# A change to a kernel

A Trainium2 kernel in Tile for eight cores. Each change is traced through the code before it is run; then its result is given, and at the end why.

## The inputs

From the reference program:

~~~python
kernel_name = 'mk_adaln_d1_jaxref_r8_cfa9b4'
~~~

The reference program's inputs, by name, type and shape, before any split over the cores:

~~~text
L0_attn_x: bfloat16 [16, 256, 128]
L0_attn_w_qkv: bfloat16 [128, 3072]
L0_attn_w_o: bfloat16 [1024, 128]
L0_attn_log_p: bfloat16 [16, 1, 1]
L0_attn_log_a: bfloat16 [16, 1, 1]
L0_attn_w1: bfloat16 [32, 32]
L0_attn_b1: bfloat16 [32]
L0_attn_w2: bfloat16 [32, 16]
L0_attn_b2: bfloat16 [16]
L0_ffn_gate_w: bfloat16 [8, 128]
L0_ffn_lb_bias: bfloat16 [8]
L0_ffn_expert_gate_w: bfloat16 [8, 64, 128]
L0_ffn_expert_up_w: bfloat16 [8, 64, 128]
L0_ffn_expert_down_w: bfloat16 [8, 128, 64]
L0_ffn_shared_gate_w: bfloat16 [128, 128]
L0_ffn_shared_up_w: bfloat16 [128, 128]
L0_ffn_shared_down_w: bfloat16 [128, 128]
L0_c: bfloat16 [16, 128]
L0_wmod: bfloat16 [128, 768]
~~~

## The kernel

This version passes the check below.

~~~python
import ml_dtypes
import numpy as np
import concourse.bass as bass
from concourse import mybir
F32 = mybir.dt.float32
BF = mybir.dt.bfloat16
HF = mybir.dt.float16
A = mybir.ActivationFunctionType
OP = mybir.AluOpType
AX = mybir.AxisListType
PSUM = bass.MemoryType.PSUM
BIG = 1e30
def input_shard_spec():
    m = ("core_a", "core_b", "hbm")
    return {"L0_attn_x": (m, None, None), "L0_c": (m, None)}
def _tables():
    d = np.arange(64)
    inv = 1.0 / 10000.0 ** (np.arange(0, 64, 2, dtype=np.float32) / 64.0)
    ang = np.arange(256, dtype=np.float32)[None, :] * inv[d % 32][:, None].astype(np.float32)
    cos, sin = np.cos(ang), np.sin(ang)
    sin = np.where((d < 32)[:, None], -sin, sin)
    cos, sin = np.tile(cos, (2, 1)), np.tile(sin, (2, 1))
    p = np.arange(128)
    m = np.arange(256)
    dist8 = np.abs(p[:, None] % 8 + 248 - m[None, :])
    future = np.where(m[None, :] - 248 > p[:, None] % 8, -BIG, 0.0)
    dist4 = np.abs(p[:, None] % 4 + 252 - np.arange(260)[None, :])
    cf = np.concatenate([dist8, future, dist4], 1).astype(np.float32)
    ident = np.eye(128)
    e8 = (p[:, None] == p[None, :] // 8) * 1.0
    e4 = (p[:, None] == np.arange(64)[None, :] // 4) * 1.0
    f4 = (p[:, None] == p[None, :] // 4) * 1.0
    mask8 = (p[:, None] % 8 == np.arange(8)[None, :]) * 1.0
    mask2 = np.concatenate([(p[:, None] % 4 + 4 * h == np.arange(8)[None, :]) * 1.0 for h in range(2)], 1)
    mask4 = (p[:, None] % 4 == np.arange(4)[None, :]) * 1.0
    cb = np.concatenate([ident, cos * 0.125, cos, sin * 0.125, sin, e8, e4, f4, mask8, mask2, mask4], 1)
    ex1 = (np.arange(8)[:, None] == np.arange(512)[None, :] // 64) * 1.0
    exn = np.where(np.arange(8)[:, None] == np.arange(512)[None, :] // 64, -BIG, 0.0)
    return cf, cb.astype(np.float16), np.concatenate([exn, ex1], 1).astype(ml_dtypes.bfloat16)
def kernel(tc, ins, outs):
    nc = tc.nc
    x, c = ins["L0_attn_x"], ins["L0_c"]
    cf_np, cb_np, exn_np = _tables()
    cf_d = nc.inline_tensor(cf_np, name="tab_f")
    cb_d = nc.inline_tensor(cb_np, name="tab_b")
    exn_d = nc.inline_tensor(exn_np, name="tab_x")
    out = outs[0]
    with (
        tc.tile_pool(name="one", bufs=1) as one,
        tc.tile_pool(name="two", bufs=2) as two,
        tc.tile_pool(name="pS", bufs=3, space=PSUM) as pS,
        tc.tile_pool(name="pH", bufs=3, space=PSUM) as pH,
        tc.tile_pool(name="pM", bufs=2, space=PSUM) as pM,
        tc.manual_schedule(engines={mybir.EngineType.Activation}),
    ):
        def misc(dt=F32, n=512):
            return pM.tile([128, n], dt, name="misc", tag="misc")
        def hbank():
            return pH.tile([128, 512], F32, name="hb", tag="hb")
        def sbank():
            return pS.tile([128, 512], F32, name="S", tag="S")
        nc.scalar.preload_act_table_set("natural_log_exp_and_others")
        xs = one.tile([128, 2, 2, 128], BF, name="xs")
        wqkv = one.tile([128, 3072], BF, name="wqkv")
        cT = one.tile([128, 2], BF, name="cT")
        wmod = one.tile([128, 768], BF, name="wmod")
        cbt = one.tile([128, cb_np.shape[1]], HF, name="cbt")
        cft = one.tile([128, cf_np.shape[1]], F32, name="cft")
        prm = one.tile([16, 3], BF, name="prm")
        w1a = one.tile([16, 32], BF, name="w1a")
        w1b = one.tile([16, 32], BF, name="w1b")
        w2 = one.tile([32, 16], BF, name="w2")
        b1t = one.tile([128, 32], BF, name="b1t")
        nc.sync.dma_start(out=xs[:].rearrange("p b k h -> p (b k) h"), in_=x[:, :, :].flatten_outer_dims().rearrange("(n p) h -> p n h", p=128))
        nc.scalar.dma_start(out=cT[:], in_=c[:, :].rearrange("b h -> h b"))
        nc.sync.dma_start(out=cbt[:], in_=cb_d[:, :])
        nc.scalar.dma_start(out=wqkv[:, 1024:2048], in_=ins["L0_attn_w_qkv"][:, 1024:2048])
        nc.sync.dma_start(out=wmod[:], in_=ins["L0_wmod"][:, :])
        nc.scalar.dma_start(out=wqkv[:, 0:1024], in_=ins["L0_attn_w_qkv"][:, 0:1024])
        nc.sync.dma_start(out=prm[:, 0:1], in_=ins["L0_attn_log_p"][:, 0, :])
        nc.sync.dma_start(out=prm[:, 1:2], in_=ins["L0_attn_log_a"][:, 0, :])
        nc.sync.dma_start(out=prm[:, 2:3], in_=ins["L0_attn_b2"][:].unsqueeze(1))
        nc.sync.dma_start(out=w1a[:], in_=ins["L0_attn_w1"][0:16, :])
        nc.sync.dma_start(out=w1b[:], in_=ins["L0_attn_w1"][16:32, :])
        nc.sync.dma_start(out=w2[:], in_=ins["L0_attn_w2"][:, :])
        nc.sync.dma_start(out=cft[:], in_=cf_d[:, :])
        nc.sync.dma_start(out=b1t[64:65, :], in_=ins["L0_attn_b1"][:].unsqueeze(0))
        nc.sync.dma_start(out=wqkv[:, 2048:3072], in_=ins["L0_attn_w_qkv"][:, 2048:3072])
        wo = one.tile([128, 8, 128], BF, name="wo")
        nc.sync.dma_start(out=wo[:], in_=ins["L0_attn_w_o"][:, :].rearrange("(k p) h -> p k h", p=128))
        wg = one.tile([128, 5, 128], BF, name="wg")
        wu = one.tile([128, 5, 128], BF, name="wu")
        wd = one.tile([128, 8, 64], BF, name="wd")
        wds = one.tile([128, 128], BF, name="wds")
        nc.sync.dma_start(out=wg[:, 0:4, :], in_=ins["L0_ffn_expert_gate_w"][:, :, :].rearrange("(k e) i h -> (e i) k h", e=2))
        nc.sync.dma_start(out=wg[:, 4, :], in_=ins["L0_ffn_shared_gate_w"][:, :])
        nc.sync.dma_start(out=wu[:, 0:4, :], in_=ins["L0_ffn_expert_up_w"][:, :, :].rearrange("(k e) i h -> (e i) k h", e=2))
        nc.sync.dma_start(out=wu[:, 4, :], in_=ins["L0_ffn_shared_up_w"][:, :])
        nc.sync.dma_start(out=wd[:], in_=ins["L0_ffn_expert_down_w"][:, :, :].rearrange("e h i -> h e i"))
        nc.sync.dma_start(out=wds[:], in_=ins["L0_ffn_shared_down_w"][:, :])
        exn = one.tile([8, 1024], BF, name="exn")
        nc.sync.dma_start(out=exn[:], in_=exn_d[:, :])
        gw = one.tile([8, 128], BF, name="gw")
        nc.sync.dma_start(out=gw[:], in_=ins["L0_ffn_gate_w"][:, :])
        lb = one.tile([1, 8], BF, name="lb")
        nc.sync.dma_start(out=lb[:], in_=ins["L0_ffn_lb_bias"][:].unsqueeze(0))
        o = 0
        def cut(n):
            nonlocal o
            r = cbt[:, o:o + n]
            o += n
            return r
        ident, cosqh, coskh, sinq, sink = cut(128), cut(256), cut(256), cut(256), cut(256)
        e8, e4, f4, mask8, mask2, mask4 = cut(128), cut(64), cut(128), cut(8), cut(16), cut(4)
        dist8, future, dist4 = cft[:, 0:256], cft[:, 256:512], cft[:, 512:772]
        QZ = one.tile([128, 2, 32, 4, 48], HF, name="QZ")
        Kr = one.tile([128, 8, 2, 256], HF, name="Kr")
        Va = one.tile([128, 2, 2, 16, 65], HF, name="Va")
        NP = 3
        Pt = [one.tile([128, 2, 256], HF, name=f"Pt{i}") for i in range(NP)]
        identb = one.tile([128, 128], BF, name="identb")
        nc.vector.tensor_copy(identb[:], ident)
        eps = one.tile([128, 1], F32, name="eps")
        nc.vector.memset(eps[:], -0.5)
        def layernorm(src, dst, n, act=False):
            st = two.tile([128, n, 6], F32, name="st")
            mv = two.tile([128, n, 2], F32, name="mv")
            for i in range(n):
                nc.vector.bn_stats(st[:, i, :], src[:, i, :])
            for i in range(n):
                nc.vector.bn_aggr(mv[:, i, :], st[:, i, :])
            ve = two.tile([128, n], F32, name="ve")
            nc.vector.tensor_scalar(ve[:], mv[:, :, 1], 1e-5, None, OP.add)
            rs = two.tile([128, n], F32, name="rs")
            if act:
                nc.scalar.activation(rs[:], ve[:], A.Ln)
                nc.scalar.activation(rs[:], rs[:], A.Exp, scale=-0.5)
            else:
                nc.gpsimd.tensor_tensor(rs[:], ve[:], eps[:, 0:1].broadcast_to([128, n]), OP.pow)
            for i in range(n):
                nc.vector.tensor_scalar(dst[:, i, :], src[:, i, :], mv[:, i, 0:1], rs[:, i:i + 1], OP.subtract, OP.mult)
        ec = one.tile([128, 2], F32, name="ec")
        nc.scalar.activation(ec[:], cT[:], A.Exp, scale=-1.0)
        nc.vector.tensor_scalar(ec[:], ec[:], 1.0, None, OP.add)
        nc.vector.reciprocal(ec[:], ec[:])
        sc = one.tile([128, 2], HF, name="sc")
        nc.vector.tensor_tensor(sc[:], ec[:], cT[:], OP.mult)
        xh = one.tile([128, 4, 128], HF, name="xh")
        layernorm(xs.rearrange("p b k h -> p (b k) h"), xh, 4, True)
        for k in range(2):
            for q in range(4):
                nc.gpsimd.memset(QZ[:, k, 8 * q:8 * q + 8].bitcast(F32), 0.0)
        nc.gpsimd.memset(Va[:, :, :, :, 64:65], 1.0)
        for t in Pt:
            nc.gpsimd.memset(t[:].bitcast(F32), 0.0)
        pm = misc()
        for i, ch in enumerate((0, 1, 3, 4)):
            nc.tensor.matmul(pm[:, 2 * i:2 * i + 2], wmod[:, ch * 128:ch * 128 + 128], sc[:], start=True, stop=True)
        modT = one.tile([128, 4, 2], F32, name="modT")
        pmv = pm[:, 0:8].rearrange("p (i b) -> p i b", b=2)
        nc.vector.tensor_copy(modT[:], pmv)
        nc.vector.tensor_scalar(modT[:, 1, :], pmv[:, 1, :], 1.0, None, OP.add)
        nc.vector.tensor_scalar(modT[:, 3, :], pmv[:, 3, :], 1.0, None, OP.add)
        wsw = one.tile([128, 2048], BF, name="wsw")
        wv = wqkv[:, 0:2048].rearrange("p (c s d) -> p c s d", s=2, d=32)
        sv = wsw.rearrange("p (c s d) -> p c s d", s=2, d=32)
        for c0 in (16, 0):
            nc.vector.tensor_copy(sv[:, c0:c0 + 16, 0, :], wv[:, c0:c0 + 16, 1, :])
            nc.vector.tensor_copy(sv[:, c0:c0 + 16, 1, :], wv[:, c0:c0 + 16, 0, :])
        hT = one.tile([128, 2, 2, 128], HF, name="hT")
        px = misc(HF, 1024)
        for i in range(4):
            nc.tensor.transpose(px[:, i * 128:i * 128 + 128], xh[:, i, :], ident)
        pxv = px[:, 0:512].rearrange("p (b k t) -> p b k t", k=2, b=2)
        for b in range(2):
            nc.vector.tensor_scalar(hT[:, :, b, :], pxv[:, b, :, :], modT[:, 1, b:b + 1], modT[:, 0, b:b + 1], OP.mult, OP.add)
        KF = one.tile([128, 256], F32, name="KF")
        KT4 = one.tile([128, 260], HF, name="KT4")
        W1S = one.tile([128, 2, 32, 4], HF, name="W1S")
        W2S = one.tile([128, 2, 16, 8], HF, name="W2S")
        W1K = one.tile([128, 32, 4], HF, name="W1K")
        HK = one.tile([128, 260], F32, name="HK")
        def tables():
            pw = misc()
            nc.tensor.matmul(pw[:, 0:32], e8[0:16, :], w1a[:], start=True, stop=True)
            nc.tensor.matmul(pw[0:64, 32:64], e4[0:16, :], w1b[:], start=True, stop=True, skip_group_check=True)
            nc.tensor.matmul(pw[:, 64:80], f4[0:32, :], w2[:], start=True, stop=True, skip_group_check=True)
            for hf in range(2):
                nc.vector.tensor_tensor(
                    W1S[:, hf], pw[:, 0:32].unsqueeze(2).broadcast_to([128, 32, 4]),
                    mask8[:, 4 * hf:4 * hf + 4].unsqueeze(1).broadcast_to([128, 32, 4]), OP.mult)
                nc.vector.tensor_tensor(
                    W2S[:, hf], pw[:, 64:80].unsqueeze(2).broadcast_to([128, 16, 8]),
                    mask2[:, 8 * hf:8 * hf + 8].unsqueeze(1).broadcast_to([128, 16, 8]), OP.mult)
            nc.vector.tensor_tensor(
                W1K[0:64], pw[0:64, 32:64].unsqueeze(2).broadcast_to([64, 32, 4]),
                mask4[0:64].unsqueeze(1).broadcast_to([64, 32, 4]), OP.mult)
            pe = misc()
            nc.tensor.matmul(pe[:, 0:3], e8[0:16, :], prm[:], start=True, stop=True)
            nc.tensor.matmul(pe[0:64, 3:6], e4[0:16, :], prm[:], start=True, stop=True, skip_group_check=True)
            pp = one.tile([128, 6], F32, name="pp")
            nc.vector.memset(pp[:], 0.0)
            nc.vector.tensor_copy(pp[:, 0:3], pe[:, 0:3])
            nc.vector.tensor_copy(pp[0:64, 3:6], pe[0:64, 3:6])
            sp = one.tile([128, 6], F32, name="sp")
            nc.vector.scalar_tensor_tensor(sp[:], pp[:], -1.0, pp[:], OP.mult, OP.max)
            yield
            nc.gpsimd.tensor_tensor(future, future, pp[:, 2:3].broadcast_to([128, 256]), OP.add)
            nc.scalar.activation(sp[:], sp[:], A.Exp, scale=-1.0)
            nc.scalar.activation(sp[:], sp[:], A.Ln, bias=1.0)
            nc.vector.scalar_tensor_tensor(sp[:], pp[:], 0.0, sp[:], OP.max, OP.add)
            npc = one.tile([128, 6], F32, name="npc")
            nc.vector.tensor_scalar(npc[:], sp[:], -1.0, None, OP.mult)
            yield
            nc.scalar.activation(KF[:], dist8, A.Ln, scale=sp[:, 1:2], bias=1.0)
            nc.vector.scalar_tensor_tensor(KF[:], KF[:], npc[:, 0:1], future, OP.mult, OP.add)
            l4 = one.tile([128, 260], F32, name="l4")
            nc.scalar.activation(l4[0:64, :], dist4[0:64, :], A.Ln, scale=sp[0:64, 4:5], bias=1.0)
            nc.vector.memset(KT4[64:96, :], 1.0)
            nc.vector.tensor_scalar(KT4[0:64, :], l4[0:64, :], npc[0:64, 3:4], None, OP.mult)
            yield
            nc.scalar.activation(W1K[64:65], b1t[64:65].unsqueeze(2).broadcast_to([1, 32, 4]), A.Copy)
            yield
            ph = misc()
            nc.tensor.matmul(ph[:, 0:260], W1K[0:65].rearrange("p c r -> p (c r)"), KT4[0:65, :], start=True, stop=True)
            nc.scalar.activation(HK[:], ph[:, 0:260], A.Copy)
            yield
        def warm(rhs, bank=hbank):
            nc.tensor.matmul(bank()[:, 0:rhs.shape[-1]], ident, rhs, start=True, stop=True)
        def rope(blk, pair, isk, bank, pool2, heat=False):
            csh = (coskh if isk else cosqh)[:, blk * 128:blk * 128 + 128]
            sn = (sink if isk else sinq)[:, blk * 128:blk * 128 + 128]
            r = two.tile([128, 2, 2, 2, 128], HF, name="r", bufs=4)
            t1 = two.tile([128, 2, 2, 128], HF, name="t1", bufs=4)
            t2 = two.tile([128, 2, 2, 128], HF, name="t2", bufs=4)
            for s in range(2):
                pq = bank()
                cc = (8 if isk else 0) + 2 * pair + s
                rhs = hT[:, blk].rearrange("p b t -> p (b t)")
                nc.tensor.matmul(pq[:, 0:256], wqkv[:, cc * 128:cc * 128 + 128], rhs, start=True, stop=True)
                nc.tensor.matmul(pq[:, 256:512], wsw[:, cc * 128:cc * 128 + 128], rhs, start=True, stop=True)
                nc.scalar.activation(r[:, s].rearrange("p q b t -> p (q b t)"), pq[:], A.Copy)
                yield
            nc.vector.tensor_tensor(t1[:], r[:, :, 0], csh.unsqueeze(1).unsqueeze(1).broadcast_to([128, 2, 2, 128]), OP.mult)
            e2 = nc.gpsimd if pool2 else nc.vector
            e2.tensor_tensor(t2[:], r[:, :, 1], sn.unsqueeze(1).unsqueeze(1).broadcast_to([128, 2, 2, 128]), OP.mult)
            if heat:
                for t in (t1, t2):
                    warm(t.rearrange("p s b t -> p (s b t)"), bank)
            if isk:
                nc.gpsimd.tensor_tensor(Kr[:, 2 * pair:2 * pair + 2, :, blk * 128:blk * 128 + 128], t1[:], t2[:], OP.add)
            else:
                for hh in range(2):
                    pr = slice(64 * hh, 64 * hh + 64)
                    dst = QZ[pr, blk, :, pair, :].rearrange("p n (s c) -> p s n c", s=3)[:, 0:3:2, :, 8 * hh:8 * hh + 8]
                    nc.vector.tensor_tensor(dst, t1[pr].rearrange("p s b (g i) -> p s (b g) i", i=8),
                                            t2[pr].rearrange("p s b (g i) -> p s (b g) i", i=8), OP.add)
            yield
        def vproj(blk, eng):
            for b in range(2):
                for s in range(2):
                    pv = misc()
                    nc.tensor.matmul(pv[:], hT[:, blk, b, :], wqkv[:, 2048 + 512 * s:2560 + 512 * s], start=True, stop=True)
                    dst, src = Va[:, blk, b, 8 * s:8 * s + 8, 0:64], pv.rearrange("p (h d) -> p h d", d=64)
                    if eng == "act":
                        nc.scalar.activation(dst, src, A.Copy)
                    else:
                        nc.vector.tensor_copy(dst, src)
                    yield
        Ts, Sb, Xb, Gb = {}, {}, {}, {}
        def unit_a(g, act):
            n = 8 * (g + 1)
            S = sbank()
            for b in range(2):
                for t in range(4):
                    for k in range(2):
                        lhsT = QZ[:, g // 16, 16 * b + g % 16, t, 16 * k:16 * k + 32]
                        nc.tensor.matmul(
                            S[32 * t:32 * t + 32, b * n:b * n + n], lhsT, Kr[:, 2 * t + k, b, 0:n],
                            start=(b == 0 and k == 0), stop=False, tile_position=(0, 32 * t), skip_group_check=True)
            X = two.tile([128, 512], HF, name="X", bufs=3)
            if act:
                nc.scalar.activation(X[:, 0:2 * n], S[:, 0:2 * n], A.Copy)
            else:
                nc.vector.tensor_copy(X[:, 0:2 * n], S[:, 0:2 * n])
            Sb[g], Xb[g] = S, X
        def unit_b(g, dve):
            n = 8 * (g + 1)
            X = Xb.pop(g)
            G = two.tile([128, 2, 512], HF, name="G", bufs=3)
            for hf in range(2):
                H = hbank()
                m0 = (252 if hf == 0 else 248) - 8 * g
                add = dve and hf == 1
                if not add:
                    nc.tensor.matmul(H[:, 0:2 * n], W1K[0:65].rearrange("p c r -> p (c r)"),
                                     KT4[0:65, m0:m0 + n].unsqueeze(1).broadcast_to([65, 2, n]), start=True, stop=False)
                nc.tensor.matmul(H[:, 0:2 * n], W1S[:, hf].rearrange("p c r -> p (c r)"), X[:, 0:2 * n], start=add, stop=True)
                if add:
                    HB = two.tile([128, 512], F32, name="HB")
                    nc.vector.tensor_tensor(HB[:, 0:2 * n].rearrange("p (b n) -> p b n", b=2), H[:, 0:2 * n].rearrange("p (b n) -> p b n", b=2),
                                            HK[:, m0:m0 + n].unsqueeze(1).broadcast_to([128, 2, n]), OP.add)
                    nc.scalar.activation(G[:, hf, 0:2 * n], HB[:, 0:2 * n], A.Gelu)
                else:
                    nc.scalar.activation(G[:, hf, 0:2 * n], H[:, 0:2 * n], A.Gelu)
            Gb[g] = G
        def unit_c(g):
            n = 8 * (g + 1)
            S, G = Sb.pop(g), Gb.pop(g)
            for hf in range(2):
                nc.tensor.matmul(S[:, 0:2 * n], W2S[:, hf].rearrange("p h r -> p (h r)"), G[:, hf, 0:2 * n],
                                 start=False, stop=hf == 1, skip_group_check=True)
            T = one.tile([128, 2, 8 * (g % 16 + 17)], F32, name=f"T{g % 16}", tag=f"T{g % 16}")[:, :, 0:n]
            mx = one.tile([128, 2], F32, name=f"mx{g}")
            for b in range(2):
                nc.vector.tensor_tensor_reduce(
                    T[:, b, :], S[:, b * n:b * n + n], KF[:, 248 - 8 * g:248 - 8 * g + n], -1.0, 3e38, OP.add, OP.min, mx[:, b:b + 1])
            (nc.vector if g < 16 else nc.gpsimd).tensor_tensor(T, T, mx.unsqueeze(2).broadcast_to([128, 2, n]), OP.subtract)
            Ts[g] = T
        PT = [one.tile([128, 2, k + 1, 16, 128], HF, name=f"PT{k}") for k in range(2)]
        def unit_exp(g, bs=(0, 1)):
            n = 8 * (g + 1)
            P = Pt[g % NP]
            b0, b1 = bs[0], bs[-1] + 1
            nc.scalar.activation(P[:, b0:b1, 0:n], Ts[g][:, b0:b1, :], A.Exp, scale=-1.0)
            k = g // 16
            pb = hbank()
            pt = pb.bitcast(HF)[:, 0:512].rearrange("p (b j t) -> p b j t", b=2, j=2)
            for b in bs:
                for jb in range(k + 1):
                    nc.tensor.transpose(pt[:, b, jb, :], P[:, b, jb * 128:jb * 128 + 128], ident)
            ii = 8 * (g % 16)
            for b in bs:
                nc.vector.tensor_copy(
                    PT[k][:, b, :, :, ii:ii + 8], pt[:, b, 0:k + 1, :].rearrange("p j (h i) -> p j h i", i=8))
        woG = one.tile([128, 2, 8, 128], HF, name="woG")
        dwG = one.tile([128, 2, 5, 128], HF, name="dwG")
        wgT = one.tile([128, 5, 128], BF, name="wgT")
        wuT = one.tile([128, 5, 128], BF, name="wuT")
        gwT = one.tile([128, 8], BF, name="gwT")
        def prep():
            pg = misc()
            for b in range(2):
                for i, ch in enumerate((2, 5)):
                    nc.tensor.matmul(pg[:, b * 256 + i * 128:b * 256 + i * 128 + 128], sc[:, b:b + 1].broadcast_to([128, 128]),
                                     wmod[:, ch * 128:ch * 128 + 128], start=True, stop=True)
            mg = two.tile([128, 512], F32, name="HB")
            sg = two.tile([128, 512], F32, name="HB")
            gab = one.tile([128, 2, 2, 128], HF, name="gab")
            nc.scalar.activation(mg[:], pg[:], A.Abs)
            nc.vector.tensor_scalar(mg[:], mg[:], 0.25, None, OP.max)
            nc.vector.tensor_scalar(sg[:], pg[:], 0.0, 2.0, OP.is_ge, OP.mult)
            nc.vector.scalar_tensor_tensor(gab.rearrange("p b i h -> p (b i h)"), sg[:], -1.0, mg[:], OP.add, OP.mult)
            yield
            for b in range(2):
                nc.gpsimd.tensor_tensor(woG[:, b], wo[:], gab[:, b, 0].unsqueeze(1).broadcast_to([128, 8, 128]), OP.mult)
            for src, dst in ((wg, wgT), (wu, wuT)):
                pw_ = misc(BF, 1024)
                for i in range(5):
                    nc.tensor.transpose(pw_[:, i * 128:i * 128 + 128], src[:, i, :], identb[:])
                nc.scalar.activation(dst.rearrange("p k h -> p (k h)"), pw_[:, 0:640], A.Copy)
            yield
            pd = misc(BF, 1024)
            for i in range(4):
                nc.tensor.transpose(pd[:, i * 128:i * 128 + 128], wd[:, 2 * i:2 * i + 2, :].rearrange("p e i -> p (e i)"), identb[:])
            nc.tensor.transpose(pd[:, 512:640], wds[:], identb[:])
            for b in range(2):
                nc.vector.scalar_tensor_tensor(
                    dwG[:, b], pd[:, 0:640].rearrange("p (k h) -> p k h", k=5), 0.5,
                    gab[:, b, 1].unsqueeze(1).broadcast_to([128, 5, 128]), OP.mult, OP.mult)
            yield
            pgw = misc(BF, 1024)
            nc.tensor.transpose(pgw[:, 0:8], gw[:], identb[0:8, 0:8])
            nc.vector.tensor_copy(gwT[:], pgw[:, 0:8])
            yield
        x1 = one.tile([128, 2, 2, 128], F32, name="x1")
        hid = one.tile([128, 2, 5, 2, 128], HF, name="hid")
        stat = one.tile([128, 2, 2, 16], HF, name="stat")
        ones = one.tile([128, 128], HF, name="ones")
        onesb = one.tile([1, 128], BF, name="onesb")
        nc.vector.memset(onesb[:], 1.0)
        x1h = one.tile([128, 2, 2, 128], HF, name="x1h")
        nc.vector.memset(ones[:], 1.0)
        def attn_out(k, bank, ev, bs=(0, 1)):
            for b in bs:
                On = two.tile([128, 16, 64], HF, name="On")
                for h0, h1 in ((0, 6), (6, 11), (11, 16)):
                    nh = h1 - h0
                    po = bank()
                    pov = po[:, 0:nh * 65].rearrange("p (h d) -> p h d", d=65)
                    for h in range(h0, h1):
                        for jb in range(k + 1):
                            nc.tensor.matmul(pov[:, h - h0, :], PT[k][:, b, jb, h, :], Va[:, jb, b, h, :], start=jb == 0, stop=jb == k)
                    ri = two.tile([128, 6], F32, name="ri")
                    nc.vector.reciprocal(ri[:, 0:nh], pov[:, :, 64])
                    nc.vector.tensor_tensor(On[:, h0:h1, :], pov[:, :, 0:64], ri[:, 0:nh].unsqueeze(2).broadcast_to([128, nh, 64]), OP.mult)
                    yield
                pot = bank().bitcast(HF)
                for i in range(8):
                    nc.tensor.transpose(pot[:, i * 128:i * 128 + 128], On[:, 2 * i:2 * i + 2, :].rearrange("p h d -> p (h d)"), ident)
                OT = two.tile([128, 8, 128], HF, name="OT")
                if ev == "act":
                    nc.scalar.activation(OT.rearrange("p k t -> p (k t)"), pot[:], A.Copy)
                elif ev == "dve":
                    nc.vector.tensor_copy(OT.rearrange("p k t -> p (k t)"), pot[:])
                else:
                    nc.vector.tensor_copy(OT[:, 0:4].rearrange("p k t -> p (k t)"), pot[:, 0:512])
                    nc.scalar.activation(OT[:, 4:8].rearrange("p k t -> p (k t)"), pot[:, 512:1024], A.Copy)
                yield
                pa = bank()
                for i in range(8):
                    nc.tensor.matmul(pa[:, 0:128], OT[:, i, :], woG[:, b, i, :], start=i == 0, stop=i == 7)
                nc.vector.tensor_tensor(x1[:, k, b, :], pa[:, 0:128], xs[:, b, k, :], OP.add)
                nc.gpsimd.tensor_copy(x1h[:, k, b, :], x1[:, k, b, :])
                yield
        def ffn(k, bank):
            xh2 = two.tile([128, 2, 128], HF, name="xh2")
            layernorm(x1[:, k], xh2, 2)
            yield
            h2 = two.tile([128, 2, 128], HF, name="h2")
            pl = bank()
            for b in range(2):
                nc.tensor.matmul(pl[:, 8 * b:8 * b + 8], onesb[:], lb[:], start=b == 0, stop=False, skip_group_check=True)
            ph = bank().bitcast(HF)
            for b in range(2):
                nc.tensor.transpose(ph[:, b * 128:b * 128 + 128], xh2[:, b, :], ident)
                nc.vector.tensor_scalar(h2[:, b, :], ph[:, b * 128:b * 128 + 128], modT[:, 3, b:b + 1], modT[:, 2, b:b + 1], OP.mult, OP.add)
                nc.tensor.matmul(pl[:, 8 * b:8 * b + 8], h2[:, b, :], gwT[:], start=False, stop=b == 1, skip_group_check=True)
            yield
            sg = two.tile([128, 2, 8], F32, name="sg")
            nc.scalar.activation(sg[:], pl[:, 0:16].rearrange("p (b e) -> p b e", b=2), A.Tanh, scale=0.5)
            nc.vector.tensor_scalar(sg[:], sg[:], 1.0, 0.5, OP.add, OP.mult)
            m8 = two.tile([128, 2, 8], F32, name="m8")
            rp = two.tile([128, 2, 8], F32, name="rp")
            for b in range(2):
                nc.vector.max(m8[:, b, :], sg[:, b, :])
            dn = two.tile([128, 2], F32, name="dn")
            nc.vector.scalar_tensor_tensor(dn[:], m8[:, :, 0], 1e-8, m8[:, :, 1], OP.add, OP.add)
            nc.vector.memset(m8[:, :, 2:8], -1.0)
            for b in range(2):
                nc.vector.match_replace(rp[:, b, :], m8[:, b, :], sg[:, b, :], -1.0)
            nsel = two.tile([128, 2, 8], BF, name="nsel")
            nc.vector.tensor_scalar(nsel[:], rp[:], 0.0, None, OP.is_ge)
            pn = bank().bitcast(BF)
            for b in range(2):
                nc.tensor.transpose(pn[0:8, b * 128:b * 128 + 128], nsel[:, b, :], identb[:])
            nsT = two.tile([8, 256], BF, name="nsT")
            nc.vector.tensor_copy(nsT[:], pn[0:8, 0:256])
            nc.vector.tensor_scalar(stat[:, k, :, 8:16], rp[:], 0.0, None, OP.is_lt)
            nc.vector.reciprocal(dn[:], dn[:])
            for b in range(2):
                nc.vector.scalar_tensor_tensor(stat[:, k, b, 0:8], sg[:, b, :], dn[:, b:b + 1], stat[:, k, b, 8:16], OP.mult, OP.mult)
            yield
            h2f = h2.rearrange("p b t -> p (b t)")
            def gate_up(ck):
                pg = bank()
                gt = pg[:, 0:256]
                masked = ck < 4
                nc.tensor.matmul(gt, wgT[:, ck, :], h2f, start=True, stop=not masked, skip_group_check=True)
                if masked:
                    nc.tensor.matmul(gt, exn[:, ck * 128:ck * 128 + 128], nsT[:], start=False, stop=True, skip_group_check=True)
                nc.tensor.matmul(pg[:, 256:512], wuT[:, ck, :], h2f, start=not masked, stop=True, skip_group_check=True)
                return pg
            prev = None
            for ck in range(6):
                cur = gate_up(ck) if ck < 5 else None
                if prev is not None:
                    th = two.tile([128, 256], F32, name="th")
                    nc.scalar.activation(th[:], prev[:, 0:256], A.Tanh, scale=0.5)
                    nc.vector.scalar_tensor_tensor(th[:], th[:], 1.0, prev[:, 0:256], OP.add, OP.mult)
                    nc.vector.tensor_tensor(hid[:, k, ck - 1].rearrange("p b t -> p (b t)"), th[:], prev[:, 256:512], OP.mult)
                prev = cur
                yield
        def ffn_late(b, bank, mid=None):
            k = 1
            xh2 = two.tile([128, 1, 128], HF, name="xl")
            layernorm(x1[:, k, b:b + 1], xh2, 1)
            yield
            h2 = two.tile([128, 128], HF, name="hl")
            pl = bank()
            nc.tensor.matmul(pl[:, 0:8], onesb[:], lb[:], start=True, stop=False, skip_group_check=True)
            ph = bank().bitcast(HF)
            nc.tensor.transpose(ph[:, 0:128], xh2[:, 0, :], ident)
            nc.vector.tensor_scalar(h2[:], ph[:, 0:128], modT[:, 3, b:b + 1], modT[:, 2, b:b + 1], OP.mult, OP.add)
            nc.tensor.matmul(pl[:, 0:8], h2[:], gwT[:], start=False, stop=True, skip_group_check=True)
            yield
            sg = two.tile([128, 8], F32, name="sl")
            nc.scalar.activation(sg[:], pl[:, 0:8], A.Tanh, scale=0.5)
            groups = ((0, 1), (2, 3), (4,))
            pgs = []
            def gate_up(cks):
                pg = bank()
                m = len(cks)
                for j, ck in enumerate(cks):
                    nc.tensor.matmul(pg[:, j * 128:j * 128 + 128], wgT[:, ck, :], h2[:], start=j == 0, stop=False, skip_group_check=True)
                for j, ck in enumerate(cks):
                    nc.tensor.matmul(pg[:, (m + j) * 128:(m + j) * 128 + 128], wuT[:, ck, :], h2[:], start=False, stop=j == m - 1, skip_group_check=True)
                return pg
            nc.vector.tensor_scalar(sg[:], sg[:], 1.0, 0.5, OP.add, OP.mult)
            m8 = two.tile([128, 8], F32, name="ml")
            rp = two.tile([128, 8], F32, name="rl")
            nc.vector.max(m8[:], sg[:])
            dn = two.tile([128, 1], F32, name="dl")
            nc.vector.scalar_tensor_tensor(dn[:], m8[:, 0:1], 1e-8, m8[:, 1:2], OP.add, OP.add)
            nc.vector.memset(m8[:, 2:8], -1.0)
            nc.vector.match_replace(rp[:], m8[:], sg[:], -1.0)
            sel = two.tile([128, 8], BF, name="el")
            nc.vector.tensor_scalar(sel[:], rp[:], 0.0, None, OP.is_lt)
            nc.vector.tensor_scalar(stat[:, k, b, 8:16], rp[:], 0.0, None, OP.is_lt)
            nc.vector.reciprocal(dn[:], dn[:])
            nc.vector.scalar_tensor_tensor(stat[:, k, b, 0:8], sg[:], dn[:], sel[:], OP.mult, OP.mult)
            pgs = [gate_up(groups[0])]
            pn = bank().bitcast(BF)
            nc.tensor.transpose(pn[0:8, 0:128], sel[:], identb[:])
            nsT = two.tile([8, 128], BF, name="nl")
            nc.vector.tensor_copy(nsT[:], pn[0:8, 0:128])
            yield
            if mid:
                mid()
            hm = one.tile([128, 4, 128], HF, name=f"hm{b}")
            for gi, cks in enumerate(groups):
                pg = pgs[gi]
                m = len(cks)
                w = m * 128
                if gi < 2:
                    pgs.append(gate_up(groups[gi + 1]))
                th = two.tile([128, 256], F32, name="th")
                u = two.tile([128, 256], HF, name="u")
                v = two.tile([128, 256], HF, name="v")
                nc.scalar.activation(th[:, 0:w], pg[:, 0:w], A.Tanh, scale=0.5)
                nc.scalar.activation(u[:, 0:w], pg[:, w:2 * w], A.Copy)
                nc.vector.scalar_tensor_tensor(v[:, 0:w], th[:, 0:w], 1.0, pg[:, 0:w], OP.add, OP.mult)
                dst = hm[:, 2 * gi:2 * gi + 2, :].rearrange("p k t -> p (k t)") if gi < 2 else hid[:, k, 4, b, :]
                nc.vector.tensor_tensor(dst, v[:, 0:w], u[:, 0:w], OP.mult)
                yield
            mk = two.tile([128, 4, 128], HF, name="mk")
            pk = bank()
            for j in range(4):
                nc.tensor.matmul(pk[:, j * 128:j * 128 + 128], exn[:, 512 + j * 128:640 + j * 128], nsT[:], start=j == 0, stop=j == 3, skip_group_check=True)
            nc.scalar.activation(mk.rearrange("p k t -> p (k t)"), pk[:], A.Copy)
            nc.vector.tensor_tensor(hid[:, k, 0:4, b, :], hm[:], mk[:], OP.mult)
            yield
        def run(g):
            for _ in g:
                pass
        def chain(*gens):
            for g in gens:
                yield from g
        def step(g, n=1):
            for _ in range(n):
                next(g, None)
        def mlp_phase(gs, side, per, act, dve, ahead=0):
            gs = list(gs)
            if not ahead:
                unit_a(gs[0], act)
            for i, g in enumerate(gs):
                if i + 1 < len(gs):
                    unit_a(gs[i + 1], act)
                unit_b(g, dve)
                if i:
                    unit_c(gs[i - 1])
                step(side, per)
            unit_c(gs[-1])
            run(side)
        cyc = [0]
        def anybank():
            cyc[0] += 1
            return (sbank, hbank, misc)[cyc[0] % 3]()
        tb = tables()
        step(tb)
        for i in range(4):
            run(rope(0, i, True, anybank, i > 0))
            warm(wqkv[:, 0:512])
            run(rope(0, i, False, anybank, False, i == 3))
            warm(wqkv[:, 0:512])
            if i != 2:
                step(tb)
        side = chain(*[rope(1, i, isk, misc, isk) for i in range(4) for isk in (True, False)], vproj(0, "act"), prep(), tb)
        mlp_phase(range(0, 16), side, 2, False, False)
        side = vproj(1, "act")
        for g in range(0, 16):
            unit_exp(g)
            step(side, 1)
        run(side)
        mlp_phase(range(16, 24), chain(attn_out(0, misc, "dve")), 2, True, True)
        side = ffn(0, misc)
        for g in range(16, 24):
            unit_exp(g)
            step(side)
            if g == 21:
                unit_a(24, False)
        run(side)
        mlp_phase(range(24, 32), iter(()), 1, True, True, 1)
        for g in range(24, 32):
            unit_exp(g, (0,))
        side = attn_out(1, anybank, "dve", (0,))
        for g in range(24, 32):
            unit_exp(g, (1,))
            if g % 2 == 0:
                step(side)
        run(side)
        mine = one.tile([128, 8], F32, name="mine")
        every = one.tile([128, 8, 8], F32, name="every")
        def exchange():
            pst = anybank()
            for i in range(4):
                nc.tensor.matmul(pst[:, 0:16], ones[:], stat[:, i // 2, i % 2, :], start=i == 0, stop=i == 3)
            psv = pst[:, 0:16].rearrange("p (f e) -> p f e", e=2)
            for e in range(2):
                nc.vector.tensor_copy(mine[64 * e:64 * e + 64, :], psv[64 * e:64 * e + 64, :, e])
            with tc.collective(replica_groups=[list(range(8))], shared_outs=[every[:]], sems=1) as cc:
                (sem,) = cc.sems
                inc = cc.remote_dma_broadcast_einops(every[:], mine[:], remote_sem=sem, repeat="R p f -> S p R f")
                cc.wait_inc(sem, inc, acquire=[every[:]])
        at, f0, f1 = attn_out(1, anybank, "both", (1,)), ffn_late(0, anybank), ffn_late(1, anybank, exchange)
        for it in (f0, at, at, f0, at, f0, at, f0, at, f0, f1, f0, f1, f0, f1, f0):
            step(it)
        run(f0)
        run(f1)
        tot = one.tile([128, 2, 4], F32, name="tot")
        nc.vector.tensor_reduce(tot.rearrange("p s c -> p (s c)"), every[:].rearrange("p r f -> p f r"), axis=AX.X, op=OP.add)
        cnt = one.tile([128, 4], F32, name="cnt")
        nc.vector.tensor_scalar(cnt[:], tot[:, 1, :], 1.0, None, OP.max)
        nc.vector.reciprocal(cnt[:], cnt[:])
        wm = one.tile([128, 4], F32, name="wm")
        nc.vector.tensor_tensor(wm[:], cnt[:], tot[:, 0, :], OP.mult)
        dwS = one.tile([128, 2, 4, 128], HF, name="dwS")
        nc.vector.tensor_scalar(dwS[:, :, 0, :], dwG[:, :, 0, :], wm[:, 0:1], None, OP.mult)
        nc.vector.tensor_scalar(dwS[:, :, 1, :], dwG[:, :, 1, :], wm[:, 1:2], None, OP.mult)
        nc.scalar.activation(dwS[:, :, 2, :], dwG[:, :, 2, :], A.Copy, scale=wm[:, 2:3])
        nc.vector.tensor_scalar(dwS[:, :, 3, :], dwG[:, :, 3, :], wm[:, 3:4], None, OP.mult)
        fin = one.tile([128, 2, 256], BF, name="fin")
        full = [one.tile([128, 8, 256], BF, name=f"full{b}") for b in range(2)]
        for b in range(2):
            pf = anybank()
            for par in range(2):
                for k in range(2):
                    dst = pf[64 * k:64 * k + 64, par * 128:par * 128 + 128]
                    nc.tensor.matmul(dst, ident[:, par::2], x1h[:, k, b, :], start=par == 0, stop=False, tile_position=(0, 64 * k), skip_group_check=True)
            for ck in (4, 0, 1, 2, 3):
                for par in range(2):
                    for k in range(2):
                        dst = pf[64 * k:64 * k + 64, par * 128:par * 128 + 128]
                        rhs = dwS[:, b, ck, :] if ck < 4 else dwG[:, b, 4, :]
                        nc.tensor.matmul(dst, hid[:, k, ck, b, par::2], rhs, start=False, stop=ck == 3 and par == 1, tile_position=(0, 64 * k), skip_group_check=True)
            if b:
                nc.scalar.activation(fin[:, b, :], pf[:, 0:256], A.Copy)
            else:
                nc.vector.tensor_copy(fin[:, b, :], pf[:, 0:256])
        with tc.collective(replica_groups=[list(range(8))], shared_outs=[full[0][:], full[1][:]], sems=2) as cc:
            incs = [cc.remote_dma_broadcast_einops(full[b][:], fin[:, b, :], remote_sem=cc.sems[b], repeat="R p f -> S p R f") for b in range(2)]
            for b in range(2):
                cc.wait_inc(cc.sems[b], incs[b], acquire=[full[b][:]])
        ov = out[:, :, :].rearrange("(r b) (p t) h -> b p r (t h)", b=2, t=2)
        for b in range(2):
            nc.sync.dma_start(out=ov[b], in_=full[b][:])
~~~

## The check

Each version is built for the chip and then run in the instruction-level simulator with its race detector on. The run must end, and the outputs must be finite and agree with the reference within bounds. A version can fail by a data race, a semaphore race, a deadlock, NaN or inf, wrong values, a read of memory that it has not written, or a refusal by the build. The simulator fills memory that was never written with NaN and refuses most reads of bytes that still belong to an earlier tile. Tile gives a tile its slot at its first write; tiles of one tag take their slots in the order in which the code first writes them, while other ready work may be reordered; a deadlock over slots is found when the kernel is built.

## Change 1, to the kernel above

~~~diff
--- before.py
+++ after.py
@@ -286,7 +286,7 @@
             Sb[g], Xb[g] = S, X
         def unit_b(g, dve):
             n = 8 * (g + 1)
-            X = Xb.pop(g)
+            X = Xb["last"] = Xb.pop(g)
             G = two.tile([128, 2, 512], HF, name="G", bufs=3)
             for hf in range(2):
                 H = hbank()
@@ -329,6 +329,7 @@
             for b in bs:
                 for jb in range(k + 1):
                     nc.tensor.transpose(pt[:, b, jb, :], P[:, b, jb * 128:jb * 128 + 128], ident)
+            nc.tensor.matmul(pb[:, 256:512], ident, P[:, bs[0], :], start=True, stop=True)
             ii = 8 * (g % 16)
             for b in bs:
                 nc.vector.tensor_copy(
@@ -562,6 +563,9 @@
                 step(side, per)
             unit_c(gs[-1])
             run(side)
+            n2 = 16 * (gs[-1] + 1)
+            for _ in range(2048 // n2):
+                warm(Xb["last"][:, 0:n2])
         cyc = [0]
         def anybank():
             cyc[0] += 1
@@ -586,11 +590,12 @@
         side = ffn(0, misc)
         for g in range(16, 24):
             unit_exp(g)
-            step(side)
+            if g in (16, 18):
+                step(side)
             if g == 21:
                 unit_a(24, False)
-        run(side)
-        mlp_phase(range(24, 32), iter(()), 1, True, True, 1)
+        step(side)
+        mlp_phase(range(24, 32), side, 1, True, True, 1)
         for g in range(24, 32):
             unit_exp(g, (0,))
         side = attn_out(1, anybank, "dve", (0,))
~~~

### Trace

1. The diff, hunk by hunk.
   - `unit_b`: `X = Xb["last"] = Xb.pop(g)` keeps a Python handle on the X tile it pops (tag X, 3 slots, HF).
   - `unit_exp`: one extra matmul into `pb[:, 256:512]` (tag hb, 3 banks), with moving operand `P[:, bs[0], :]` from `Pt[g % 3]`.
   - `mlp_phase` tail: `2048 // n2` calls of `warm` on `Xb["last"][:, 0:n2]`, each taking an hb bank.
   - Driver: `ffn(0, misc)` is stepped at g = 16 and 18 and once after the loop. The rest goes into `mlp_phase(range(24, 32), side, 1, True, True, 1)`. This touches tag misc (2 banks) and the th, hid and stat tiles.

2. The handle. The right side is evaluated once, so both names get the popped tile, and key `"last"` never equals an integer g. At the end of phase one the last `unit_b` is g=15, and `gs` is a list because of `gs = list(gs)`. That gives n2 = 16·16 = 256. `unit_a(15)` wrote `X[:, 0:2 * n]` with n = 128, so 256 columns. For g=23, n2 = 384 = 2·192; for g=31, n2 = 512 = 2·256. Every column read was written.

3. Could X have lost its slot by then? X tiles are made only in `unit_a`. After `unit_b(15)` come `unit_c(14)`, side steps, `unit_c(15)`, `run(side)` and the warms; no `unit_a` lies between. The next is `unit_a(16)`, after the warms in program order. In phase two the next is `unit_a(24, False)` at g == 21 of the exp loop, also later. X24 replaces X21 in the three slots, while X23 is the warm operand. Phase three ends at X31 with no successor. The release waits on all accessors, the warms among them, so the late reads stay within the tile's life.

4. The warm matmul itself. `warm` writes `bank()[:, 0:rhs.shape[-1]]` with `ident` (HF) stationary and X (HF) moving, giving fp32 PSUM of at most 512 columns, one bank. Counts are 8, 5 and 4. Can 8 warms deadlock on 3 hb slots? Each tile has a single PE writer and no reader, so its release needs only that matmul to finish. Earlier hb tiles (H of the last `unit_b`) are released by Gelu on ACT or the HB add on DVE, and neither waits on a warm. The chain runs one way only.

5. The matmul inside `unit_exp`. `pb` is [128, 512] fp32, 2 KiB. `pt = pb.bitcast(HF)[:, 0:512]` covers bytes 0 to 1023, which is fp32 columns 0 to 255. The new output is columns 256 to 511, bytes 1024 to 2047. There is no byte overlap, and out [128, 256] matches rhs [128, 256].

6. Does `start=True` damage the transposes' results? The Trainium skill's PSUM page says that first_mm clears written bits across the 2 KiB bank but leaves data that the matmul does not write. It also says a 2-byte transpose never accumulates, so it needs no bit kept. The transposed bytes survive whichever way the PE orders the two, and nothing later accumulates into this bank before the tile ends. Values in `pt` are intact.

7. Does the DVE copy of `pt` collide with this PE write in the same bank? The skill's PSUM page makes PE write against VectorE read in one bank × quadrant a collision even for disjoint columns, so an order is required. The matmul precedes `nc.vector.tensor_copy(PT[k][...], pt...)` in the code, and both go through one tile `pb`. Tile's bank tracker serializes any same-bank pair of two engines within a tensor, regardless of columns. The copy therefore waits for the matmul. The two copies for b = 0 and 1 both follow it.

8. Are all 256 columns of `P[:, bs[0], :]` written? For k = 0 the transposes read only columns 0:128, but the matmul reads 128:256 too. `for t in Pt: nc.gpsimd.memset(t[:].bitcast(F32), 0.0)` clears all three buffers completely. At g=0, exp writes columns 0:8 and the rest are zero. At g=17, `Pt[2]` has 0:144 written and zeros above. At g=31, n = 256. T has had its row minimum subtracted, so exp(-T) is at most 1 and masked terms go to 0; no inf reaches PSUM.

9. The split calls: `unit_exp(24, (0,))` … `(31, (0,))` read `P[:, 0]`, and the `(1,)` calls read `P[:, 1]`, each just written by its own exp for 0:n. The next exp into the same Pt, three g later, is a write after this read, which Tile tracks. The extra matmul adds no cycle, since it waits only for earlier work: that exp, the memset of `Pt` and the bank.

10. Step counts of `ffn(0, misc)`: one yield after layernorm, one after the logits, one after nsT and stat, then six in `for ck in range(6)`; nine in all. New schedule: first yield at g=16, second at 18, third after the loop, then six of the eight steps in `mlp_phase`, with the generator's end reached on the seventh. `step` uses `next(g, None)`, so the remaining step and `run(side)` are harmless.

11. Does anything consume ffn output too early? `hid[:, 0]` is read only in the final down projection. `stat[:, 0]` is read in `exchange`, reached through `ffn_late(1)` after phase three. `x1[:, 0]`, which ffn reads, was written by `attn_out(0, ...)` drained in phase two. Producers all precede.

12. Misc banks while ffn is stretched. `pl` and `ph` are taken in segment two, and `pl` is held until Tanh in segment three. Between them run unit_exp 19 to 23 and `unit_a(24)`, which use hb and S only. `pn` is third and takes a bank freed by `ph` or `pl`, both with earlier readers. In phase three the units use S and hb; only `gate_up` takes misc. At ck = 2, banks of ck 1 (prev) and 2 (cur) are live; ck 0's bank was read by ACT Tanh and DVE in the previous segment. Two slots suffice.

13. ACT runs in code order under `manual_schedule`. At g=25 the order is X copy of 26, Gelu of 25 twice, then Tanh on ck 0's bank. That Tanh needs only PE matmuls on `wgT`, `h2`, `exn` and `nsT`, all made before. Can PE be stuck on something behind Tanh? `gate_up(ck=1)` needs the second misc bank, freed by `pn`'s earlier DVE copy. No ACT item waits on a later ACT item. The skill's ScalarE page says the back end puts a load before each activation that needs one.

14. Two-slot tiles held longer: xh2, h2 and nsT. Names h2 and nsT are allocated only once, since `ffn_late` uses hl and nl. `th` rotates within ffn, with DVE readers before the next reuse. The HB tag belongs to unit_b and prep, and prep finished in phase one. No overlap.

15. Weighing. The riskiest new access is the fp32 matmul into the upper half of a bank whose lower half DVE reads. It closes by its place before the `tensor_copy` on the same tile with bank-level ordering, and by first_mm clearing bits, not data. The late X read closes by the release, which waits on all accessors, the warms among them. No fault was found, so the forecast is a pass, with a small residue for how the build treats mixed-type views of `pb`.

Verdict before the run: it passes the check (chance of passing: 90 in 100).

### Result

The version passed the check.

## Why change 1 passed

A near version read memory that it had not written, or went out of bounds:

~~~text
concourse.bass_interp.WorkerFailure: Worker process crashed during simulation: 1 (exit code 1), 2 (exit code 1), 3 (exit code 1), 4 (exit code 1), 5 (exit code 1), 6 (exit code 1), 7 (exit code 1), 8 (exit code 1)
Worker 1 raised RuntimeError: Attempt to read data for sbuf tensor X_1064 (id: 169) accessed memory that's potentially conflicting with
- X_431 (line 281, id: 90)
(The other workers' errors are in this exception's `raised`, and on stderr.)
~~~

From that version to this one:

~~~diff
--- before.py
+++ after.py
@@ -280,6 +280,4 @@
                             start=(b == 0 and k == 0), stop=False, tile_position=(0, 32 * t), skip_group_check=True)
             X = two.tile([128, 512], HF, name="X", bufs=3)
-            if g < 3:
-                nc.gpsimd.memset(X[:].bitcast(F32), 0.0)
             if act:
                 nc.scalar.activation(X[:, 0:2 * n], S[:, 0:2 * n], A.Copy)
@@ -566,6 +564,7 @@
             unit_c(gs[-1])
             run(side)
-            for _ in range(4):
-                warm(Xb["last"][:, 0:512])
+            n2 = 16 * (gs[-1] + 1)
+            for _ in range(2048 // n2):
+                warm(Xb["last"][:, 0:n2])
         cyc = [0]
         def anybank():
~~~

The place most easily broken is the late read of X. `X[:, 0:2 * n]` is all that `unit_a` writes, so the tile from g=15 holds 256 written columns of 512, and the one from g=23 holds 384. The change computes `n2 = 16 * (gs[-1] + 1)`, giving 256, 384 and 512, and `warm(Xb["last"][:, 0:n2])` reads exactly those columns.

The near version read `Xb["last"][:, 0:512]` and zeroed whole X tiles only under `if g < 3:`. With `bufs=3` those zeros belong to the first three tiles. A later tile in the same slot does not inherit them: columns it has not written still count as the earlier tile's bytes. The message says this: `X_1064` was read over memory still conflicting with `X_431`. Likely these are g=15 and g=0, which share a slot (15 mod 3 = 0), but the message does not give g. The deciding rule, that a read of bytes still belonging to an earlier tile is refused, comes from the stated check and the message. Dropping the memset is harmless because no read passes n2. The result shows nothing about a chip run of either version (not run).

The trace in hindsight. The forecast was right. Step 2 decided it: it matched n2 against `X[:, 0:2 * n]` at g=15, 23 and 31, which is the limit the near version broke. Step 3 adds that no `unit_a` runs between the last `unit_b` and the warms. Step 13's "needs only" is too narrow: by the bank order of step 7, that Tanh also waits for the `wuT` matmul into the same bank; `wuT` was made in phase one, so the conclusion stands. The counts recompute: 8, 5 and 4 warms, nine yields in `ffn`, six of eight phase-three steps used. The result settles step 15's doubt about mixed-type views of `pb`, and the slot questions of steps 4 and 12. The PSUM bank order of step 7 is not shown for a chip (not run).

To carry over. When an extra read is added to a tile from a rotating tag, compare its columns with those that this very tile wrote; a memset of an earlier tile in the same slot does not cover the rest.
